# A change to a kernel

A Trainium2 kernel in raw Bass. Each change is traced through the code before it is run; then its result is given, and at the end why.

## The inputs

From the reference program:

~~~python
kernel_name = 'mk_conv_preact_d2_conv_nchw256_f65ef7'
~~~

The reference program's inputs, by name, type and shape:

~~~text
x: float32 [2, 256, 64, 64]
L0_conv_qkv_w: float32 [768, 256]
L0_conv_height_rel: float32 [127, 64]
L0_conv_width_rel: float32 [127, 64]
L1_conv_to_seq_w: float32 [256, 256]
L1_conv_to_seq_b: float32 [256]
L1_conv_in_proj_w: float32 [1024, 256]
L1_conv_conv_w: float32 [512, 4]
L1_conv_conv_b: float32 [512]
L1_conv_x_proj_w: float32 [48, 512]
L1_conv_dt_proj_w: float32 [512, 16]
L1_conv_dt_proj_b: float32 [512]
L1_conv_A_log: float32 [512, 16]
L1_conv_D: float32 [512]
L1_conv_out_proj_w: float32 [256, 512]
L1_conv_from_seq_w: float32 [256, 256]
L1_conv_from_seq_b: float32 [256]
~~~

## The kernel

This version passes the check below. Parts that the changes do not touch are left out, as marked.

~~~python
from contextlib import ExitStack
import concourse.bass as bass
from concourse import mybir
F32 = mybir.dt.float32
F32R = mybir.dt.float32r
ALU = mybir.AluOpType
ACT = mybir.ActivationFunctionType
AX = mybir.AxisListType
BATCH, C, HH, WW = 2, 256, 64, 64
L = HH * WW
P = 128
KT = C // P
EPS = 1e-5
HEADS, D = 4, 64
SCALE = float(D) ** -0.5
QB = 512
NB = L // QB
QT = QB // P
NKT = L // P
GK = 2
NG = NKT // GK
NCH = L // 512
REL = 2 * WW - 1
YQ = QB // WW
PREP_UNITS = 20
PREP_ACT, PREP_DVE, BLK_ACT = 28, 20, 3
DI, NS, DC, DR = 512, 16, 4, 16
DB = DI // P
T = 512
NC = L // T
GN_DVE = 25
def stand_apart(e, passed):
    e.sem_inc(passed, 1)
def group_norm(nc, role, e, gi, xn, loaded, s, t):
# ... lines 35 to 68 left out
GN_STATS, GN_ALL = 18, 2 * 25 - 4
def gn_stats(nc, e, b, xn, loaded, s, t):
    e.wait_ge(loaded, 16 * b + 16)
    for k in range(KT):
        for j in range(L // 512):
            nc.vector.bn_stats(t["st"][:, k, j, :], xn[:, k, j * 512:(j + 1) * 512]).then_inc(s["gn_dve"], 1)
    e.wait_ge(s["gn_dve"], b * GN_STATS + 16)
    for k in range(KT):
        nc.vector.bn_aggr(t["mv"][:, k, :], t["st"][:, k, :, :].rearrange("p a b -> p (a b)")).then_inc(s["gn_dve"], 1)
# ... lines 78 to 104 left out
def gn_tiles(sb, layer):
    return {"st": sb(layer + "_gn_stats", [P, KT, L // 512, 6]), "mv": sb(layer + "_gn_meanvar", [P, KT, 2]),
            "mg": sb(layer + "_gn_group", [P, KT, 2]), "df": sb(layer + "_gn_diff", [P, KT]), "sq": sb(layer + "_gn_square", [P, KT]),
            "va": sb(layer + "_gn_var", [P, KT]), "sd": sb(layer + "_gn_sd", [P, KT]), "rs": sb(layer + "_gn_rstd", [P, KT])}
def attention_layer(nc, x, x1, w_qk, w_v, height_rel, width_rel, key_hot, pos_hot, identity, group_mean):
    with ExitStack() as ctx:
        def sb(name, shape, dt=F32):
            return ctx.enter_context(nc.sbuf_tensor(name, shape, dt))
        def sem(name):
            return ctx.enter_context(nc.semaphore(name))
# ... lines 115 to 134 left out
        gavg = sb("a_gavg", [P, P])
        col_max = sb("a_col_max", [P, QT, HH])
        row_sum = sb("a_row_sum", [P, QT, HH])
        q_max = sb("a_q_max", [P, QT])
        r_less = sb("a_r_less", [P, QT, 3 * D])
        rh = sb("a_rh", [P, QT, 66])
        ones = sb("a_ones", [P, D])
        weighed = sb("a_weighed", [D, QB])
        rec = sb("a_rec", [P, QT])
        x_res = sb("a_x_res", [D, 2, QB])
        t = gn_tiles(sb, "a")
        t["gavg"] = gavg
        sc = ctx.enter_context(nc.psum_tensor("a_scores", [P, 2, GK, QB], F32))
        mx = ctx.enter_context(nc.psum_tensor("a_mx", [P, 2, 512], F32))
        oa = ctx.enter_context(nc.psum_tensor("a_oa", [P, QB], F32))
        mi = ctx.enter_context(nc.psum_tensor("a_mi", [P, 512], F32))
        t["gps"] = mi
        rh_ps = mx[:, 0, 0:QT * 66].rearrange("p (t r) -> p t r", t=QT)
        s = {n: sem("a_" + n) for n in ("gn_dve", "gn_pe", "gn_act")}
        const_in, x_in, wh_in = (sem("a_" + n) for n in ("const_in", "x_in", "wh_in"))
        res_in, x1_out = ([sem(f"a_{n}{k}") for k in range(2)] for n in ("res_in", "x1_out"))
        ones_set, hot_in = sem("a_ones_set"), sem("a_hot_in")
        passed = t["passed"] = sem("a_passed")
        proj_mm, prep_act, prep_dve, prep_pool = (sem("a_" + n) for n in ("proj_mm", "prep_act", "prep_dve", "prep_pool"))
        first_act, blk_act, rh_dve = (sem("a_" + n) for n in ("first_act", "blk_act", "rh_dve"))
        blk_pool, mx_mm, mx_red, rh_mm, sum_dve, max_dve, rp_dve, tr_mm, hi_act, lo_dve = (
            sem("a_" + n) for n in ("blk_pool", "mx_mm", "mx_red", "rh_mm", "sum_dve", "max_dve", "rp_dve", "tr_mm",
                                    "hi_act", "lo_dve"))
        score_mm, exp_act, lo_p, sum_pool, pv_mm, half_dve, oa_read, total_mm, rec_dve, spread_mm, norm_dve, out_pool = (
            sem("a_" + n) for n in ("score_mm", "exp_act", "lo_p", "sum_pool", "pv_mm", "half_dve", "oa_read", "total_mm",
                                    "rec_dve", "spread_mm", "norm_dve", "out_pool"))
        EXP0, LO0, SUM0 = 4, 2, 2
        def exp_count(B, g, which):
            return EXP0 + 2 * (B * NG + g) + which
        MAX_AT = {g: list(range(3 * (g - 1), min(3 * (g - 1) + 3, QT * NCH))) for g in range(1, 12)}
        N_CONST = 5
        def unit_bank(u):
            return sc[:, (u % 4) // 2, u % 2, :]
        def main_blocks(e, body):
            body(0, 0, 0, 2)
            body(0, 1, 1, 2)
            with e.Fori(1, NB // 2 - 1) as ii:
                body(ii, 0, 2, 2)
                body(ii, 1, 2, 2)
            body(NB // 2 - 1, 0, 2, 1)
            body(NB // 2 - 1, 1, 2, 0)
        block = ctx.enter_context(nc.Block())
        @block.sync
        def _(sp):
# ... lines 184 to 186 left out
            with sp.Fori(0, BATCH) as b:
                sp.wait_ge(proj_mm, b * (HEADS * PREP_UNITS))
                sp.dma_start(xn[:, :, :], x[bass.ds(b, 1), :, :].rearrange("o (k p) l -> (o p) k l", p=P)).then_inc(x_in, 16)
                with sp.Fori(0, HEADS) as h:
                    H = b * HEADS + h
                    sp.wait_ge(proj_mm, H * PREP_UNITS)
                    for k in range(KT):
                        for role in range(2):
                            sp.dma_start(w_head[:, k, 1 - role, :], w_qk[k * P:(k + 1) * P, bass.ds(h, 1), role, :]
                                         .rearrange("p o d -> p (o d)")).then_inc(wh_in, 16)
                    for i in range(NB):
                        sp.wait_ge(x1_out[i % 2], H * (8 * NB) + 16 * (i // 2))
                        sp.dma_start(x_res[:, i % 2, :], x[bass.ds(b, 1), bass.ds(h * D, D), i * QB:(i + 1) * QB]
                                     .rearrange("o c l -> (o c) l")).then_inc(res_in[i % 2], 16)
            for k in range(2):
                sp.wait_ge(x1_out[k], 8 * BATCH * HEADS * NB)
        @block.gpsimd
        def _(pool):
# ... lines 205 to 209 left out
            def q_low(H, i, sl, sums_done):
                B = H * NB + i
                pool.wait_ge(sum_pool, SUM0 + sums_done)
                pool.wait_ge(first_act, 3 * B + 2)
                stand_apart(pool, passed)
                nc.gpsimd.tensor_tensor(m_lo[0:D, sl, :], q_all[:, bass.ds(i * QB, QB)], m_hi[0:D, sl, :], ALU.subtract).then_inc(blk_pool, 1)
                pool.wait_ge(blk_pool, B + 1)
            with pool.Fori(0, BATCH) as b:
                with pool.Fori(0, HEADS) as h:
                    H = b * HEADS + h
# ... lines 220 to 224 left out
                    def finish(done, i, sl):
                        pool.wait_ge(norm_dve, done)
                        pool.wait_ge(res_in[sl], H * (8 * NB) + 8 * (i - sl) + 16)
                        stand_apart(pool, passed)
                        nc.gpsimd.tensor_tensor(x_res[:, sl, :], weighed[:, :], x_res[:, sl, :], ALU.add).then_inc(out_pool, 1)
                        pool.wait_ge(out_pool, done)
                        pool.dma_start(x1[bass.ds(b, 1), bass.ds(h * D, D), bass.ds(i * QB, QB)].rearrange("o c l -> (o c) l"),
                                       x_res[:, sl, :]).then_inc(x1_out[sl], 16)
                    def body(ii, sl, before, after):
                        i = 2 * ii + sl
                        B = H * NB + i
                        for g in range(1, NG):
                            pool.wait_ge(exp_act, exp_count(B, g, 1))
                            if g == 1:
                                if before:
                                    pool.wait_ge(total_mm, B - 1)
                                nc.gpsimd.tensor_tensor(p_sum[:, sl, :, :], probs[:, 0, :, :], probs[:, 1, :, :],
                                                        ALU.add).then_inc(sum_pool, 2)
                                if after:
                                    q_low(H, i + 1, 1 - sl, B * NG + 2)
                            else:
                                pool.wait_ge(sum_pool, SUM0 + B * NG + g)
                                nc.gpsimd.tensor_tensor(p_sum[:, sl, :, :], p_sum[:, sl, :, :], probs[:, g % 2, :, :],
                                                        ALU.add).then_inc(sum_pool, 1)
                            if g == 7 and before:
                                finish(B, i - 1, 1 - sl)
                        if not after:
                            finish(B + 1, i, sl)
                    main_blocks(pool, body)
        @block.scalar
        def _(act):
            act.sem_inc(exp_act, EXP0)
            def first_operands(H, i, sl):
                blk = bass.ds(i * QB, QB)
                act.wait_ge(rh_mm, H * NB + i)
                nc.scalar.activation(q_blk[:, :], q_all[:, blk], ACT.Copy).then_inc(first_act, 1)
                nc.scalar.activation(m_hi[0:D, sl, :], q_all[:, blk], ACT.Copy).then_inc(first_act, 1)
                nc.scalar.activation(m_hi[D:P, sl, :], w_all[D:P, blk], ACT.Copy).then_inc(first_act, 1)
            def other_operand(i, sl, n):
                blk = bass.ds(i * QB, QB)
                dst, src = ((m_lo[D:P, sl, :], q_all[:, blk]), (m_pos[0:D, sl, 0, :], w_all[0:D, blk]),
                            (m_pos[0:D, sl, 1, :], w_all[0:D, blk]))[n]
                nc.scalar.activation(dst, src, ACT.Copy).then_inc(blk_act, 1)
            with act.Fori(0, BATCH) as b:
                group_norm(nc, "scalar", act, b, xn, x_in, s, t)
                with act.Fori(0, HEADS) as h:
                    H = b * HEADS + h
                    for u in range(NCH):
                        act.wait_ge(proj_mm, H * PREP_UNITS + u + 1)
                        cols = slice(u * 512, (u + 1) * 512)
                        nc.scalar.activation(k_hl[0:D, cols], unit_bank(u)[0:D, :], ACT.Copy, scale=SCALE).then_inc(prep_act, 1)
                        nc.scalar.activation(q_all[:, cols], unit_bank(u)[D:P, :], ACT.Copy).then_inc(prep_act, 1)
                    for u in range(8, 16):
                        act.wait_ge(proj_mm, H * PREP_UNITS + u + 1)
                        nc.scalar.activation(w_all[D:P, :].rearrange("p (y x) -> p x y", x=WW)[:, 8 * (u - 8):8 * (u - 7), :],
                                             unit_bank(u)[D:P, :].rearrange("p (x y) -> p x y", x=8), ACT.Copy).then_inc(prep_act, 1)
                    act.wait_ge(prep_act, H * PREP_ACT + 24)
                    first_operands(H, 0, 0)
                    act.wait_ge(prep_dve, H * PREP_DVE + 16)
                    for n in range(3):
                        other_operand(0, 0, n)
                    for u in range(16, 20):
                        act.wait_ge(proj_mm, H * PREP_UNITS + u + 1)
                        nc.scalar.activation(v_hl[:, 8 * (u - 16):8 * (u - 15), 0:D],
                                             unit_bank(u).rearrange("p (t d) -> p t d", t=8), ACT.Copy).then_inc(prep_act, 1)
                    def r_hi(B, sl):
                        act.wait_ge(tr_mm, B + 1)
                        nc.scalar.activation(m_pos[D:P, sl, :, :], mx[D:P, :, :], ACT.Copy).then_inc(hi_act, 1)
                    first_operands(H, 1, 1)
                    r_hi(H * NB, 0)
                    def body(ii, sl, before, after):
                        i = 2 * ii + sl
                        B = H * NB + i
                        for g in range(NG):
                            act.wait_ge(score_mm, B * NG + g + 1)
                            act.wait_ge(lo_p, LO0 + B * NG + g - 1)
                            act.wait_ge(sum_pool, SUM0 + B * NG + g - 1)
                            nc.scalar.activation(probs[:, g % 2, :, :], sc[:, g % 2, :, :], ACT.Exp).then_inc(exp_act, 1)
                            nc.scalar.activation(p_hi[:, g % 4, :, :], sc[:, g % 2, :, :], ACT.Exp).then_inc(exp_act, 1)
                            if after and 1 <= g <= 3:
                                other_operand(i + 1, 1 - sl, g - 1)
                            if after and g == 13:
                                r_hi(B + 1, 1 - sl)
                            if after == 2 and g == NG - 1:
                                first_operands(H, i + 2, sl)
                    main_blocks(act, body)
        @block.vector
        def _(dve):
            dve.sem_inc(lo_p, LO0)
            with dve.Fori(0, BATCH) as b:
                group_norm(nc, "vector", dve, b, xn, x_in, s, t)
                with dve.Fori(0, HEADS) as h:
                    H = b * HEADS + h
                    for u in range(NCH):
                        dve.wait_ge(prep_act, H * PREP_ACT + 2 * u + 1)
                        cols = slice(u * 512, (u + 1) * 512)
                        nc.vector.scalar_tensor_tensor(out=k_hl[D:P, cols], in0=unit_bank(u)[0:D, :], scalar=SCALE,
                                                       in1=k_hl[0:D, cols], op0=ALU.mult, op1=ALU.subtract).then_inc(prep_dve, 1)
                    for u in range(8, 16):
                        dve.wait_ge(prep_act, H * PREP_ACT + 8 + u + 1)
                        hi, lo = (w_all[r, :].rearrange("p (y x) -> p x y", x=WW)[:, 8 * (u - 8):8 * (u - 7), :]
                                  for r in (slice(D, P), slice(0, D)))
                        nc.vector.tensor_tensor(lo, unit_bank(u)[D:P, :].rearrange("p (x y) -> p x y", x=8), hi,
                                                ALU.subtract).then_inc(prep_dve, 1)
                    def height_copy(B):
                        dve.wait_ge(rh_mm, B + 1)
                        nc.vector.tensor_copy(rh[:, :, 0:HH + 1], rh_ps[:, :, 0:HH + 1]).then_inc(rh_dve, 1)
                    def column_max(B, ks):
                        for k in ks:
                            qt, c = divmod(k, NCH)
                            dve.wait_ge(mx_mm, B * (QT * NCH) + k + 1)
                            nc.vector.tensor_reduce(col_max[:, qt, c * 8:(c + 1) * 8],
                                                    mx[:, k % 2, :].rearrange("p (y x) -> p y x", x=WW), AX.X, ALU.max).then_inc(mx_red, 1)
                    def less_max(B):
                        dve.wait_ge(rh_dve, B + 1)
                        dve.wait_ge(mx_red, B * (QT * NCH) + QT * NCH)
                        for half in range(2):
                            r = slice(half * D, half * D + D)
                            nc.vector.tensor_tensor(row_sum[r, :, :], rh[r, :, 1 - half:1 - half + HH], col_max[r, :, :], ALU.add).then_inc(sum_dve, 1)
                        dve.wait_ge(sum_dve, 2 * B + 2)
                        nc.vector.tensor_reduce(q_max[:, :], row_sum[:, :, :], AX.X, ALU.max).then_inc(max_dve, 1)
                        dve.wait_ge(max_dve, B + 1)
                        for half in range(2):
                            r = slice(half * D, half * D + D)
                            for kh in range(2):
                                c0 = 1 - half + kh * 32
                                nc.vector.tensor_tensor(r_less[r, :, D + kh * D:2 * D + kh * D].rearrange("p t (a y) -> p t a y", a=2),
                                                        rh[r, :, c0:c0 + 32].unsqueeze(2).to_broadcast([D, QT, 2, 32]),
                                                        q_max[r, :].unsqueeze(2).unsqueeze(3).to_broadcast([D, QT, 2, 32]),
                                                        ALU.subtract).then_inc(rp_dve, 1)
                    def r_lo(B, sl):
                        dve.wait_ge(hi_act, B + 1)
                        nc.vector.tensor_tensor(m_pos[96:P, sl, :, :], mx[96:P, :, :], m_pos[96:P, sl, :, :], ALU.subtract).then_inc(lo_dve, 1)
                    def low_probs(B, g):
                        dve.wait_ge(exp_act, exp_count(B, g, 2))
                        nc.vector.tensor_tensor(p_lo[:, g % 4, :, :], probs[:, g % 2, :, :], p_hi[:, g % 4, :, :],
                                                ALU.subtract).then_inc(lo_p, 1)
                    def take_weighed(done):
                        dve.wait_ge(pv_mm, done * NG)
                        dve.wait_ge(out_pool, done - 1)
                        nc.vector.tensor_copy(weighed[:, :], oa[D:P, :]).then_inc(half_dve, 1)
                        dve.wait_ge(half_dve, done)
                        nc.vector.tensor_tensor(weighed[:, :], oa[0:D, :], weighed[:, :], ALU.add).then_inc(oa_read, 1)
                    def invert_totals(done):
                        dve.wait_ge(total_mm, done)
                        nc.vector.reciprocal(rec[:, :], mi[:, 0:QT]).then_inc(rec_dve, 1)
                    def normalise(done):
                        dve.wait_ge(spread_mm, done)
                        dve.wait_ge(oa_read, done)
                        nc.vector.tensor_tensor(weighed[:, :], weighed[:, :], mi[0:D, :], ALU.mult).then_inc(norm_dve, 1)
                    height_copy(H * NB)
                    for u in range(16, 20):
                        column_max(H * NB, range((u - 16) * NCH, (u - 15) * NCH))
                        dve.wait_ge(prep_act, H * PREP_ACT + 8 + u + 1)
                        v8 = v_hl[:, 8 * (u - 16):8 * (u - 15), :]
                        nc.vector.tensor_tensor(v8[:, :, D:P], unit_bank(u).rearrange("p (t d) -> p t d", t=8), v8[:, :, 0:D],
                                                ALU.subtract).then_inc(prep_dve, 1)
                    less_max(H * NB)
                    r_lo(H * NB, 0)
                    def body(ii, sl, before, after):
                        i = 2 * ii + sl
                        B = H * NB + i
                        for g in range(NG):
                            if after and g == 1:
                                height_copy(B + 1)
                            if after:
                                column_max(B + 1, MAX_AT.get(g, []))
                            if after and g == 12:
                                less_max(B + 1)
                            if g >= 1:
                                low_probs(B, g - 1)
                            elif before:
                                low_probs(B - 1, NG - 1)
                            if before and g == 1:
                                take_weighed(B)
                            if before and g == 3:
                                invert_totals(B)
                            if before and g == 5:
                                normalise(B)
                            if after and g == 14:
                                r_lo(B + 1, 1 - sl)
                        if not after:
                            low_probs(B, NG - 1)
                            take_weighed(B + 1)
                            invert_totals(B + 1)
                            normalise(B + 1)
                    main_blocks(dve, body)
        @block.tensor
        def _(pe):
            pe.wait_ge(const_in, 16 * N_CONST)
            pe.wait_ge(hot_in, 32)
            pe.wait_ge(ones_set, 2)
            with pe.Fori(0, BATCH) as b:
                group_norm(nc, "tensor", pe, b, xn, x_in, s, t)
                pe.wait_ge(s["gn_dve"], b * GN_DVE + GN_DVE)
                stand_apart(pe, passed)
                with pe.Fori(0, HEADS) as h:
                    H = b * HEADS + h
                    pe.wait_ge(wh_in, H * 64 + 64)
                    pe.wait_ge(exp_act, exp_count(H * NB, -1, 2))
                    def bank_free(u):
                        if u >= 4:
                            if u < 12:
                                pe.wait_ge(prep_act, H * PREP_ACT + 2 * (u - 4) + 2)
                            pe.wait_ge(prep_dve, H * PREP_DVE + u - 4 + 1)
                    for u in range(NCH):
                        bank_free(u)
                        for k in range(KT):
                            mm = nc.tensor.matmul(unit_bank(u), w_head[:, k, :, :].rearrange("p a d -> p (a d)"),
# ... lines 434 to 436 left out
                    for u in range(8, 16):
                        bank_free(u)
                        stand_apart(pe, passed)
                        for j in range(8):
                            xq = (u - 8) * 8 + j
                            mm = nc.tensor.matmul(unit_bank(u)[D:P, j * HH:(j + 1) * HH], wrel[:, WW - 1 - xq:2 * WW - 1 - xq],
                                                  q_all[:, :].rearrange("p (y x) -> p x y", x=WW)[:, xq, :], start=True, stop=True)
                        mm.then_inc(proj_mm, 1)
                    def value_tile(u, j):
                        tok = slice(((u - 16) * 8 + j) * P, ((u - 16) * 8 + j + 1) * P)
                        for k in range(KT):
                            mm = nc.tensor.matmul(unit_bank(u)[:, j * D:(j + 1) * D], xn[:, k, tok],
                                                  w_val[:, k, bass.ds(h * D, D)], start=(k == 0), stop=(k == KT - 1))
                        if j == 7:
                            mm.then_inc(proj_mm, 1)
                    def height_logits(B, i):
                        pe.wait_ge(first_act, 3 * B + 1)
                        pe.wait_ge(lo_dve, B)
                        for qt in range(QT):
                            win = hrel[:, bass.ds(WW - 2 - 2 * qt - i * YQ, HH + 1)]
                            mm = nc.tensor.matmul(rh_ps[:, qt, 0:HH + 1], q_blk[:, qt * P:(qt + 1) * P], win, start=True, stop=True)
                        mm.then_inc(rh_mm, 1)
                    def max_scores(B, sl, k):
                        qt, c = divmod(k, NCH)
                        if k == 0:
                            pe.wait_ge(first_act, 3 * B + 3)
                            pe.wait_ge(rh_dve, B + 1)
                        elif k >= 2:
                            pe.wait_ge(mx_red, B * (QT * NCH) + k - 1)
                        nc.tensor.matmul(mx[:, k % 2, :], m_hi[:, sl, qt * P:(qt + 1) * P], k_pos[:, c * 512:(c + 1) * 512],
                                         start=True, stop=True).then_inc(mx_mm, 1)
                    def turn(B):
                        pe.wait_ge(rp_dve, 4 * B + 4)
                        for half in range(2):
                            for qt in range(QT):
                                mm = nc.tensor.transpose(mx[:, half, qt * P:(qt + 1) * P], r_less[:, qt, half * D:half * D + P], ident[:, :])
                        mm.then_inc(tr_mm, 1)
                    def scores(B, g, j, sl):
                        kt = g * GK + j
                        keys = slice(kt * P, (kt + 1) * P)
                        half, kp = divmod(kt, NKT // 2)
                        if j == 0:
                            pe.wait_ge(exp_act, exp_count(B, g - 2, 2))
                        nc.tensor.matmul(sc[:, g % 2, j, :], k_pos[:, keys], m_hi[:, sl, :], start=True, stop=False)
                        nc.tensor.matmul(sc[:, g % 2, j, :], k_hl[:, keys], m_lo[:, sl, :], start=False, stop=False)
                        mm = nc.tensor.matmul(sc[:, g % 2, j, :], pos[:, kp * P:(kp + 1) * P], m_pos[:, sl, half, :],
                                              start=False, stop=True)
                        if j == GK - 1:
                            mm.then_inc(score_mm, 1)
                    def weigh(B, g, part):
                        if part == 0:
                            pe.wait_ge(exp_act, exp_count(B, g, 2))
                            if g == 0:
                                pe.wait_ge(oa_read, B)
                        else:
                            pe.wait_ge(lo_p, LO0 + B * NG + g + 1)
                        for j in range(GK):
                            kt = g * GK + j
                            mm = nc.tensor.matmul(oa[:, :], v_hl[:, kt, :], (p_hi, p_lo)[part][:, g % 4, j, :],
                                                  start=(kt == 0 and part == 0), stop=(kt == NKT - 1 and part == 1))
                        if part == 1:
                            mm.then_inc(pv_mm, 1)
                    def totals(done, sl):
                        pe.wait_ge(sum_pool, SUM0 + done * NG)
                        pe.wait_ge(norm_dve, done - 1)
                        for qt in range(QT):
                            for j in range(GK):
                                mm = nc.tensor.matmul(mi[:, qt:qt + 1], p_sum[:, sl, j, qt * P:(qt + 1) * P], ones[:, 0:1],
                                                      start=(j == 0), stop=(j == GK - 1))
                        mm.then_inc(total_mm, 1)
                    def spread(done):
                        pe.wait_ge(rec_dve, done)
                        for qt in range(QT):
                            mm = nc.tensor.matmul(mi[0:D, qt * P:(qt + 1) * P], rec[:, qt:qt + 1].to_broadcast([P, D]), ident[:, :],
                                                  start=True, stop=True)
                        mm.then_inc(spread_mm, 1)
                    height_logits(H * NB, 0)
                    pe.wait_ge(prep_pool, H * NCH + NCH)
                    for u in range(16, 20):
                        bank_free(u)
                        for j in range(8):
                            max_scores(H * NB, 0, (u - 16) * NCH + j)
                            value_tile(u, j)
                    turn(H * NB)
                    pe.wait_ge(prep_dve, H * PREP_DVE + PREP_DVE)
                    stand_apart(pe, passed)
                    def body(ii, sl, before, after):
                        i = 2 * ii + sl
                        B = H * NB + i
                        pe.wait_ge(lo_dve, B + 1)
                        pe.wait_ge(blk_act, B * BLK_ACT + BLK_ACT)
                        pe.wait_ge(blk_pool, B + 1)
                        stand_apart(pe, passed)
                        for g in range(NG):
                            ks = list(MAX_AT.get(g, [])) if after else []
                            def one_max():
                                if ks:
                                    max_scores(B + 1, 1 - sl, ks.pop(0))
                            back = (B, g - 2) if g >= 2 else (B - 1, NG - 2 + g) if before else None
                            scores(B, g, 0, sl)
                            one_max()
                            scores(B, g, 1, sl)
                            if after and g == 0:
                                height_logits(B + 1, i + 1)
                            if back:
                                weigh(*back, 0)
                            one_max()
                            if back:
                                weigh(*back, 1)
                            one_max()
                            if before and g == 2:
                                totals(B, 1 - sl)
                            if before and g == 4:
                                spread(B)
                            if after and g == 13:
                                turn(B + 1)
                        if not after:
                            for g in (NG - 2, NG - 1):
                                weigh(B, g, 0)
                                weigh(B, g, 1)
                            totals(B + 1, sl)
                            spread(B + 1)
                    main_blocks(pe, body)
def mamba_layer(nc, x1, out, w_to, b_to, w_in, conv_w, conv_b, w_x, w_dt, b_dt, a_log, d_skip, w_out, w_from, b_from,
                identity, group_mean, pick):
    with ExitStack() as ctx:
        def sb(name, shape, dt=F32):
            return ctx.enter_context(nc.sbuf_tensor(name, shape, dt))
        def sem(name):
            return ctx.enter_context(nc.semaphore(name))
# ... lines 567 to 582 left out
        RING = 4
# ... lines 584 to 597 left out
        yp = ctx.enter_context(nc.psum_tensor("m_yp", [P, DB, T], F32))
        wk = ctx.enter_context(nc.psum_tensor("m_wk", [P, 4, T], F32))
        s = {n: sem("m_" + n) for n in ("gn_dve", "gn_pe", "gn_act")}
        passed = sem("m_passed")
# ... lines 602 to 612 left out
        NCHUNK = BATCH * NC
        FRONT = {1: ["SEQ0", "SEQ1"], 4: ["U0", "U1"], 5: ["U2", "U3"], 6: ["Z0", "Z1"], 7: ["Z2", "Z3"], 10: ["XD"],
                 11: ["DT0", "DT1", "DT2", "DT3"]}
        POST = {2: ["OUT0", "OUT1"], 3: ["FROM0", "FROM1"]}
        def order(front, post, states, first_bc):
            units = []
            for n in range(NS):
                if states and n + 1 < NS + (1 if front else 0):
                    units += [f"B{(n + 1) % NS}", f"C{(n + 1) % NS}"]
                units += (FRONT.get(n, []) if front else []) + (POST.get(n, []) if post else [])
            return units + (["B0", "C0"] if first_bc else [])
        ORDER = {"pro": order(True, False, False, True), "first": order(True, False, True, False),
                 "mid": order(True, True, True, False), "last": order(False, True, True, False),
                 "epi": order(False, True, False, False)}
        def act_reads(name):
            return name[:2] != "SE" and name[:2] != "FR"
        def dve_reads(name):
            return name[:2] in ("SE", "FR", "XD")
        class Place:
            def __init__(self, kind, CH):
                self.kind, self.CH = kind, CH
            def before(self, reads):
                def n(kind):
                    return sum(reads(x) for x in ORDER[kind])
                if self.kind == "pro":
                    return 0
                if self.kind == "first":
                    return n("pro")
                if self.kind == "epi":
                    return n("pro") + n("first") + (NCHUNK - 2) * n("mid") + n("last")
                return n("pro") + n("first") + (self.CH - 1) * n("mid")
            def upto(self, name, reads):
                units = ORDER[self.kind]
                return self.before(reads) + sum(reads(x) for x in units[:units.index(name) + 1])
            def mm(self, name):
                return self.upto(name, lambda x: True)
            def act(self, name):
                return self.upto(name, act_reads)
            def dve(self, name):
                return self.upto(name, dve_reads)
            def bank(self, name):
                return wk[:, ORDER[self.kind].index(name) % 4, :]
        def at_least(e, sem_, value):
            if isinstance(value, int) and value <= 0:
                return
            e.wait_ge(sem_, value)
        def chunks(e, body):
            last = NC // 2 - 1
            for b in range(BATCH):
                for q in range(2):
                    body("first" if b == 0 and q == 0 else "mid", b, q, b * NC + q, q)
                with e.Fori(1, last) as cc:
                    for q in range(2):
                        body("mid", b, 2 * cc + q, 2 * cc + (b * NC + q), q)
                for q in range(2):
                    c = 2 * last + q
                    body("last" if b == BATCH - 1 and q == 1 else "mid", b, c, b * NC + c, q)
        def chunk_of(tensor, b, c, off):
            if isinstance(c, int):
                b, c = divmod(b * NC + c + off, NC)
                return tensor[b, :, c * T:(c + 1) * T].rearrange("(k p) l -> p k l", p=P)
            return tensor[b, :, bass.ds((c + off) * T, T)].rearrange("(k p) l -> p k l", p=P)
# ... lines 675 to 678 left out
        def _(sp):
            sp.dma_start(xn_all, x1[0, :, :].rearrange("(k p) l -> p k l", p=P)).then_inc(all_in, 16)
            for dst, src in consts:
                sp.dma_start(dst[tuple(slice(None) for _ in dst.shape)], src).then_inc(const_in, 16)
            sp.dma_start(s_dt[4 * NS:5 * NS, :], w_dt).then_inc(const_in, 16)
            sp.dma_start(x_in_t[:, :, :], chunk_of(x1, 0, 0, 0)).then_inc(xc_in, 16)
# ... lines 685 to 690 left out
            def body(kind, b, c, CH, q):
                at = Place(kind, CH)
                if kind != "last" and not (isinstance(CH, int) and CH + 2 >= NCHUNK):
                    sp.wait_ge(wk_mm, at.mm("SEQ1"))
                    sp.dma_start(x_in_t[:, :, :], chunk_of(x1, b, c, 2)).then_inc(xc_in, 16)
                if kind != "first":
                    sp.wait_ge(wk_dve, at.dve("FROM1"))
                    sp.dma_start(chunk_of(out, b, c, -1), x_res[:, :, :]).then_inc(out_out, 16)
                    sp.wait_ge(out_out, CH * 16)
                    sp.dma_start(x_res[:, :, :], chunk_of(x1, b, c, 0)).then_inc(res_in, 16)
# ... lines 701 to 707 left out
            def low_part(CH):
                pool.wait_ge(one_dve, CH + 1)
                nc.gpsimd.tensor_tensor(low_e[:, :, :], low_e[:, :, :], e_abs[:, :, :], ALU.subtract).then_inc(low_pool, 1)
            def gate(CH, q):
                pool.wait_ge(yd_dve, (CH + 1) * DB)
                nc.gpsimd.tensor_tensor(y[:, :, :], y[:, :, :], z_act[:, q, :, :], ALU.mult).then_inc(y_pool, 1)
            low_part(0)
            def body(kind, b, c, CH, q):
                at = Place(kind, CH)
                pool.wait_ge(du_dve, CH + 1)
                for n in range(NS):
                    if n == 0:
                        b_ready = Place("pro", 0).act("B0") if kind == "first" else at.before(act_reads) - 1
                    else:
                        b_ready = at.act(f"B{n}")
                    pool.wait_ge(wk_act, b_ready)
                    at_least(pool, y_mm, CH * NS + n - (RING - 1))
                    nc.gpsimd.tensor_tensor(ring[:, n % RING, :, :], du[:, :, :],
                                            bc_all[:, n % 2, 0:1, :].to_broadcast([P, DB, T]), ALU.mult).then_inc(dbu, 1)
                    if n == 1 and kind != "first":
                        gate(CH - 1, 1 - q)
                    if n == 13 and kind != "last":
                        low_part(CH + 1)
# ... lines 731 to 769 left out
            def copy_row(at, n, k, CH):
                name = f"{'BC'[k]}{n % NS}"
                act.wait_ge(wk_mm, at.mm(name))
                at_least(act, (dbu, hc_done)[k], CH * NS + n - 1)
                nc.scalar.activation(bc_all[:, n % 2, k, :], at.bank(name), ACT.Copy).then_inc(wk_act, 1)
# ... lines 775 to 779 left out
            def body(kind, b, c, CH, q):
                at = Place(kind, CH)
                act.wait_ge(delta_dve, CH + 1)
                act.wait_ge(a_dve, 1)
                for n in range(NS):
                    at_least(act, scan, CH * (NS * DB) + (n - 1) * DB)
                    for k in range(DB):
                        nc.scalar.activation(d_a[:, n % 2, k, :], delta[:, k, :], ACT.Exp, scale=a_neg[:, k, n:n + 1]).then_inc(da_act, 1)
                    if n + 1 < NS or kind != "last":
                        for k in range(2):
                            copy_row(at, n + 1, k, CH)
                    if kind != "last":
                        front(at, n, CH + 1, 1 - q)
                    if kind != "first":
                        post(at, n)
            def post(at, n):
                if n == 2:
                    for k in range(KT):
                        act.wait_ge(wk_mm, at.mm(f"OUT{k}"))
                        nc.scalar.activation(o_in[:, k, :], at.bank(f"OUT{k}"), ACT.Copy).then_inc(wk_act, 1)
# ... lines 800 to 802 left out
        def _(dve):
            dve.wait_ge(a_act, 1)
            nc.vector.tensor_scalar(a_neg[:, :, :], a_exp[:, :, :], -1.0, None, ALU.mult).then_inc(a_dve, 1)
            for b in range(BATCH):
                gn_stats(nc, dve, b, xn_all, all_in, s, tiles[b])
# ... lines 808 to 811 left out
            def front(at, n, CH, q, b):
# ... lines 813 to 817 left out
                if n == 1:
                    for k in range(KT):
                        dve.wait_ge(wk_mm, at.mm(f"SEQ{k}"))
                        nc.vector.tensor_scalar(seq[:, k, :], at.bank(f"SEQ{k}"), s_bto[:, k:k + 1], None, ALU.add).then_inc(wk_dve, 1)
                if 5 <= n < 5 + DB:
                    k = n - 5
# ... lines 824 to 850 left out
            def seam(CH, q):
                at_least(dve, da_act, CH * (NS * DB))
                at_least(dve, dbu, CH * NS)
                dve.wait_ge(sum_dve, CH + 1)
                dve.wait_ge(v_act, (CH + 1) * DB)
                nc.vector.tensor_tensor(delta[:, :, :], relu_v[:, :, :], log_e[:, :, :], ALU.add).then_inc(delta_dve, 1)
                dve.wait_ge(delta_dve, CH + 1)
                nc.vector.tensor_tensor(du[:, :, :], delta[:, :, :], u_act[:, q, :, :], ALU.mult).then_inc(du_dve, 1)
            def skip(CH, q):
                dve.wait_ge(y_mm, (CH + 1) * NS)
                for k in range(DB):
                    nc.vector.scalar_tensor_tensor(out=y[:, k, :], in0=u_act[:, q, k, :], scalar=s_d[:, k:k + 1],
                                                   in1=yp[:, k, :], op0=ALU.mult, op1=ALU.add).then_inc(yd_dve, 1)
            def residual(at, CH):
                dve.wait_ge(res_in, 16 * CH + 16)
                for k in range(KT):
                    dve.wait_ge(wk_mm, at.mm(f"FROM{k}"))
                    nc.vector.scalar_tensor_tensor(out=x_res[:, k, :], in0=at.bank(f"FROM{k}"), scalar=s_bfrom[:, k:k + 1],
                                                   in1=x_res[:, k, :], op0=ALU.add, op1=ALU.add).then_inc(wk_dve, 1)
# ... lines 870 to 872 left out
            def body(kind, b, c, CH, q):
                at = Place(kind, CH)
                if isinstance(CH, int) and CH % NC == 0 and CH > 0:
                    dve.wait_ge(st_dve, CH * NS)
                    nc.vector.memset(state[:, :, :], 0.0).then_inc(state0, 1)
                for n in range(NS):
                    r = n % RING
                    dve.wait_ge(dbu, CH * NS + n + 1)
                    if n == 0:
                        at_least(dve, st_dve, CH * NS)
                        dve.wait_ge(state0, b + 1)
                    for k in range(DB):
                        dve.wait_ge(da_act, CH * (NS * DB) + n * DB + k + 1)
                        nc.vector.tensor_tensor_scan(ring[:, r, k, :], d_a[:, n % 2, k, :], ring[:, r, k, :],
                                                     state[:, k, n:n + 1], ALU.mult, ALU.add).then_inc(scan, 1)
                    dve.wait_ge(scan, CH * (NS * DB) + (n + 1) * DB)
                    nc.vector.tensor_copy(state[:, :, n], ring[:, r, :, T - 1]).then_inc(st_dve, 1)
                    if n == 0 and kind != "first":
                        skip(CH - 1, 1 - q)
                    if kind != "last":
                        front(at, n, CH + 1, 1 - q, (b + 1 if c == NC - 1 else b) if isinstance(c, int) else b)
                    dve.wait_ge(st_dve, CH * NS + n + 1)
                    if n == 0:
                        c_ready = Place("pro", 0).act("C0") if kind == "first" else at.before(act_reads)
                    else:
                        c_ready = at.act(f"C{n}")
                    dve.wait_ge(wk_act, c_ready)
                    nc.vector.tensor_tensor(ring[:, r, :, :], ring[:, r, :, :],
                                            bc_all[:, n % 2, 1:2, :].to_broadcast([P, DB, T]), ALU.mult).then_inc(hc_done, 1)
                    if n == 3 and kind != "first":
                        residual(at, CH - 1)
                if kind != "last":
                    seam(CH + 1, 1 - q)
# ... lines 906 to 909 left out
        def _(pe):
# ... lines 911 to 914 left out
            pe.wait_ge(s["gn_dve"], GN_ALL)
            def bank_free(at, name):
                units = ORDER[at.kind]
                i = units.index(name)
                if i < 4:
                    at_least(pe, wk_act, at.before(act_reads))
                    at_least(pe, wk_dve, at.before(dve_reads))
                elif dve_reads(units[i - 4]):
                    pe.wait_ge(wk_dve, at.dve(units[i - 4]))
                else:
                    pe.wait_ge(wk_act, at.act(units[i - 4]))
            def project(at, name, w, m, src, k_tiles):
                bank_free(at, name)
                for k in range(k_tiles):
                    mm = nc.tensor.matmul(at.bank(name), w[:, k, m * P:(m + 1) * P], src(k), start=(k == 0), stop=(k == k_tiles - 1))
                mm.then_inc(wk_mm, 1)
# ... lines 931 to 955 left out
            def post(at, n, CH):
                if n == 2:
                    pe.wait_ge(y_pool, CH + 1)
                    for m in range(KT):
                        project(at, f"OUT{m}", s_out, m, lambda k: y[:, k, :], DB)
                if n == 3:
                    pe.wait_ge(wk_act, at.act("OUT1"))
                    for m in range(KT):
                        project(at, f"FROM{m}", s_from, m, lambda k: o_in[:, k, :], KT)
            def copy_rows(at, n, q):
                for k in range(2):
                    name = f"{'BC'[k]}{n % NS}"
                    bank_free(at, name)
                    nc.tensor.matmul(at.bank(name), s_pick[:, k * NS + n % NS, :], bc[:, q, :], start=True, stop=True).then_inc(wk_mm, 1)
# ... lines 970 to 974 left out
            def body(kind, b, c, CH, q):
                at = Place(kind, CH)
                def add_up(n):
                    pe.wait_ge(hc_done, CH * NS + n + 1)
                    if n == 0:
                        at_least(pe, yd_dve, CH * DB)
                    for k in range(DB):
                        mm = nc.tensor.matmul(yp[:, k, :], ident[:, :], ring[:, n % RING, k, :], start=(n == 0), stop=(n == NS - 1))
                    mm.then_inc(y_mm, 1)
                for n in range(NS):
                    if n + 1 < NS:
                        copy_rows(at, n + 1, q)
                    elif kind != "last":
                        pe.wait_ge(wk_dve, at.dve("XD"))
                        copy_rows(at, n + 1, 1 - q)
                    if kind != "last":
                        front(at, n, CH + 1, 1 - q)
                    if kind != "first":
                        post(at, n, CH - 1)
                    if n >= 1:
                        add_up(n - 1)
                add_up(NS - 1)
# ... lines 997 to 999 left out
ATT_IN = ["w_qk", "w_v", "height_rel", "width_rel", "key_hot", "pos_hot", "identity", "group_mean"]
MAM_IN = ["w_to", "b_to", "w_in", "conv_w", "conv_b", "w_x", "w_dt", "b_dt", "a_log", "d_skip", "w_out", "w_from", "b_from",
# ... lines 1002 to 1010 left out
    def rows(v):
        return np.ascontiguousarray(np.swapaxes(v.reshape(v.shape[0] // P, P, *v.shape[1:]), 0, 1))
# ... lines 1013 to 1041 left out
def kernel(**inputs):
# ... lines 1043 to 1047 left out
    dram = {n: nc.dram_tensor(n, v.shape, mybir.dt.from_np(v.dtype), kind="ExternalInput").ap() for n, v in arrays.items()}
    x1 = nc.dram_tensor("x1", [BATCH, C, L], F32).ap()
    out = nc.dram_tensor("out", [BATCH, C, L], F32, kind="ExternalOutput").ap()
# ... lines 1051 to 1055 left out
~~~

## The check

Each version is built for the chip and then run in the instruction-level simulator with its race detector on. The run must end, and the outputs must be finite and agree with the reference within bounds. A version can fail by a data race, a semaphore race, a deadlock, NaN or inf, wrong values, a read of memory that it has not written, or a refusal by the build. The simulator fills memory that was never written with NaN and refuses most reads of bytes that still belong to an earlier tile. The race detector takes semaphore waits and drains, with what follows from them, as order. Queue order serves between TensorE's matmuls and transposes, except in the row-tile case below; on another engine it does not order a compute instruction's write after an earlier compute instruction's read, whatever the distance. It also counts as data races, when nothing orders them, two engines on one PSUM bank and 32-partition quadrant, reads included; two matmuls from different row tiles of one tiling mode into one bank and quadrant; and two Pool instructions in which different Q7 cores both read or both write the same 16 partitions, the cores being counted from each operand's start partition. A wait on an engine's compute instruction covers its earlier compute instructions. Most reads of SBUF or PSUM bytes last written under another tensor's name are refused, padding included.

## Change 1, to the kernel above

~~~diff
--- before.py
+++ after.py
@@ -166,7 +166,10 @@
         EXP0, LO0, SUM0 = 4, 2, 2
         def exp_count(B, g, which):
             return EXP0 + 2 * (B * NG + g) + which
-        MAX_AT = {g: list(range(3 * (g - 1), min(3 * (g - 1) + 3, QT * NCH))) for g in range(1, 12)}
+        MAX_COUNT = (0,2,2,3,3,3,3,3,3,3,3,4,0,0,0,0)
+        MAX_AT = [range(sum(MAX_COUNT[:g]), sum(MAX_COUNT[:g + 1])) for g in range(NG)]
+        LAST_WEIGHED = ((NG - 3, NG - 2), (NG - 1,), ())
+        HEIGHT_AT, HEIGHT_COPY_AT, LESS_AT, TURN_AT, R_HI_AT, R_LO_AT, TAKE_AT = 0, 1, 12, 14, 14, 15, 1
         N_CONST = 5
         def unit_bank(u):
             return sc[:, (u % 4) // 2, u % 2, :]
@@ -283,15 +286,19 @@
                     act.wait_ge(prep_dve, H * PREP_DVE + 16)
                     for n in range(3):
                         other_operand(0, 0, n)
-                    for u in range(16, 20):
+                    def value_hi(u):
                         act.wait_ge(proj_mm, H * PREP_UNITS + u + 1)
                         nc.scalar.activation(v_hl[:, 8 * (u - 16):8 * (u - 15), 0:D],
                                              unit_bank(u).rearrange("p (t d) -> p t d", t=8), ACT.Copy).then_inc(prep_act, 1)
                     def r_hi(B, sl):
                         act.wait_ge(tr_mm, B + 1)
                         nc.scalar.activation(m_pos[D:P, sl, :, :], mx[D:P, :, :], ACT.Copy).then_inc(hi_act, 1)
+                    value_hi(16)
+                    value_hi(17)
                     first_operands(H, 1, 1)
+                    value_hi(18)
                     r_hi(H * NB, 0)
+                    value_hi(19)
                     def body(ii, sl, before, after):
                         i = 2 * ii + sl
                         B = H * NB + i
@@ -303,7 +310,7 @@
                             nc.scalar.activation(p_hi[:, g % 4, :, :], sc[:, g % 2, :, :], ACT.Exp).then_inc(exp_act, 1)
                             if after and 1 <= g <= 3:
                                 other_operand(i + 1, 1 - sl, g - 1)
-                            if after and g == 13:
+                            if after and g == R_HI_AT:
                                 r_hi(B + 1, 1 - sl)
                             if after == 2 and g == NG - 1:
                                 first_operands(H, i + 2, sl)
@@ -373,36 +380,41 @@
                         dve.wait_ge(oa_read, done)
                         nc.vector.tensor_tensor(weighed[:, :], weighed[:, :], mi[0:D, :], ALU.mult).then_inc(norm_dve, 1)
                     height_copy(H * NB)
-                    for u in range(16, 20):
-                        column_max(H * NB, range((u - 16) * NCH, (u - 15) * NCH))
+                    def value_lo(u):
                         dve.wait_ge(prep_act, H * PREP_ACT + 8 + u + 1)
                         v8 = v_hl[:, 8 * (u - 16):8 * (u - 15), :]
                         nc.vector.tensor_tensor(v8[:, :, D:P], unit_bank(u).rearrange("p (t d) -> p t d", t=8), v8[:, :, 0:D],
                                                 ALU.subtract).then_inc(prep_dve, 1)
+                    column_max(H * NB, range(16))
+                    value_lo(16)
+                    column_max(H * NB, range(16, 32))
                     less_max(H * NB)
+                    value_lo(17)
+                    value_lo(18)
                     r_lo(H * NB, 0)
+                    value_lo(19)
                     def body(ii, sl, before, after):
                         i = 2 * ii + sl
                         B = H * NB + i
                         for g in range(NG):
-                            if after and g == 1:
+                            if after and g == HEIGHT_COPY_AT:
                                 height_copy(B + 1)
                             if after:
-                                column_max(B + 1, MAX_AT.get(g, []))
-                            if after and g == 12:
-                                less_max(B + 1)
+                                column_max(B + 1, MAX_AT[g])
+                            if after and g == R_LO_AT:
+                                r_lo(B + 1, 1 - sl)
                             if g >= 1:
                                 low_probs(B, g - 1)
                             elif before:
                                 low_probs(B - 1, NG - 1)
-                            if before and g == 1:
+                            if before and g == TAKE_AT:
                                 take_weighed(B)
+                            if after and g == LESS_AT:
+                                less_max(B + 1)
                             if before and g == 3:
                                 invert_totals(B)
                             if before and g == 5:
                                 normalise(B)
-                            if after and g == 14:
-                                r_lo(B + 1, 1 - sl)
                         if not after:
                             low_probs(B, NG - 1)
                             take_weighed(B + 1)
@@ -512,14 +524,19 @@
                         mm.then_inc(spread_mm, 1)
                     height_logits(H * NB, 0)
                     pe.wait_ge(prep_pool, H * NCH + NCH)
-                    for u in range(16, 20):
+                    for u in (16, 17):
                         bank_free(u)
                         for j in range(8):
-                            max_scores(H * NB, 0, (u - 16) * NCH + j)
+                            for k in range(2):
+                                max_scores(H * NB, 0, 2 * (8 * (u - 16) + j) + k)
                             value_tile(u, j)
+                    bank_free(18)
+                    for j in range(8):
+                        value_tile(18, j)
                     turn(H * NB)
-                    pe.wait_ge(prep_dve, H * PREP_DVE + PREP_DVE)
-                    stand_apart(pe, passed)
+                    bank_free(19)
+                    for j in range(8):
+                        value_tile(19, j)
                     def body(ii, sl, before, after):
                         i = 2 * ii + sl
                         B = H * NB + i
@@ -528,30 +545,31 @@
                         pe.wait_ge(blk_pool, B + 1)
                         stand_apart(pe, passed)
                         for g in range(NG):
-                            ks = list(MAX_AT.get(g, [])) if after else []
+                            ks = list(MAX_AT[g]) if after else []
                             def one_max():
                                 if ks:
                                     max_scores(B + 1, 1 - sl, ks.pop(0))
-                            back = (B, g - 2) if g >= 2 else (B - 1, NG - 2 + g) if before else None
+                            if not before and g == 1:
+                                pe.wait_ge(prep_dve, H * PREP_DVE + PREP_DVE)
+                                stand_apart(pe, passed)
+                            back = [(B, g - 3)] if g >= 3 else [(B - 1, n) for n in LAST_WEIGHED[g]] if before else []
                             scores(B, g, 0, sl)
                             one_max()
                             scores(B, g, 1, sl)
-                            if after and g == 0:
+                            if after and g == HEIGHT_AT:
                                 height_logits(B + 1, i + 1)
-                            if back:
-                                weigh(*back, 0)
-                            one_max()
-                            if back:
-                                weigh(*back, 1)
-                            one_max()
+                            for part in range(2):
+                                for group in back:
+                                    weigh(*group, part)
+                                one_max()
                             if before and g == 2:
                                 totals(B, 1 - sl)
                             if before and g == 4:
                                 spread(B)
-                            if after and g == 13:
+                            if after and g == TURN_AT:
                                 turn(B + 1)
                         if not after:
-                            for g in (NG - 2, NG - 1):
+                            for g in (NG - 3, NG - 2, NG - 1):
                                 weigh(B, g, 0)
                                 weigh(B, g, 1)
                             totals(B + 1, sl)
~~~

### Trace

1. The diff in order.
 - Constants: `MAX_AT` becomes a list over 16 groups cut from `MAX_COUNT`. `LAST_WEIGHED` and seven position names are new.
 - ScalarE preparation: `value_hi(u)` is interleaved with `first_operands` and `r_hi` (sc banks, `v_hl`, `prep_act`). In the block, `r_hi` moves from group 13 to 14.
 - VectorE preparation: `value_lo` is interleaved with `column_max`, `less_max` and `r_lo`. In the block, `r_lo` moves from 14 to 15 and goes before `low_probs`; `less_max` goes after it.
 - TensorE preparation: two max scores per value tile in units 16 and 17, then unit 18, `turn`, unit 19. The wait on all of `prep_dve` leaves the preparation.
 - TensorE block: that wait comes back at g=1 of the first block. Weighing lags three groups. `turn` moves to 14, and the final drain covers three groups.

2. `MAX_COUNT`. NG = 32/2 = 16 and the tuple has 16 entries: 0, 2, 2, eight 3s, 4, four 0s. The sum is 4 + 24 + 4 = 32 = QT*NCH. `MAX_AT[1]` = {0,1}, `MAX_AT[2]` = {2,3}, `MAX_AT[3]` = {4,5,6}, `MAX_AT[10]` = {25,26,27}, `MAX_AT[11]` = {28,29,30,31}. VectorE is to reduce every index. How many TensorE issues is taken up in step 7.

3. Preparation, bank reuse. Units 16 to 19 use sc[0,0], sc[0,1], sc[1,0], sc[1,1]. Does the first block's `scores(B, 0, ...)` overwrite units 16 and 17 before they are read, now that the full `prep_dve` wait comes later? The body begins with `pe.wait_ge(lo_dve, B + 1)`. On VectorE, `r_lo(H * NB, 0)` follows `value_lo(16)`, `(17)` and `(18)`, and a wait on an instruction covers its earlier ones. Each `value_lo` waited for the matching `value_hi` through `prep_act` (H*28 + 25, 26, 27), so ScalarE's reads are covered too. Units 18 and 19 sit in the g=1 banks, and there `pe.wait_ge(prep_dve, H * PREP_DVE + PREP_DVE)` stands before the scores. The reuse is ordered.

4. Preparation, cycles. For H=0, TensorE issues scores 0 to 15 with unit 16, needing `mx_red` up to 14. VectorE reduces 0 to 15, then `value_lo(16)` needs `prep_act` 25, which needs `proj_mm` 17, already on its way. Scores 16 to 31 follow with unit 17. Then `less_max` gives `rp_dve` 4. Unit 18 needs only `prep_dve` 15, and `turn` needs `rp_dve` 4. ScalarE runs `value_hi(18)` (`proj_mm` 19) before `r_hi`; VectorE runs `value_lo(18)` before `r_lo`; unit 19 follows `turn` on all three engines. Totals are 24+4 = 28 and 16+4 = 20, as the constants say. No cycle arises. `first_operands(H, 1, 1)` still waits on `rh_mm`, so `q_blk` has been read by block 0's height logits first.

5. Weighing three groups late. `p_hi` and `p_lo` have four slots. Could ScalarE write slot g%4 while group g-4 is still being weighed? TensorE weighs g-4 in iteration g-1, before `scores(B, g, ...)`. ScalarE waits for `score_mm` B*16+g+1, which covers that weighing, and VectorE's `p_lo` write follows through `exp_act`. Across blocks, groups 13 and 14 are weighed at g=0 and group 15 at g=1, ahead of the scores that free slots 1, 2 and 3; group 12 goes at iteration 15. The ring holds. `weigh(B, 0, 0)` at g=3 waits `oa_read` B, which `take_weighed` raises after `pv_mm` B*16, reached at g=1. Without a predecessor the list is empty until g=3, and the last block drains 13, 14 and 15, so 16 increments of `pv_mm` per block remain.

6. `turn` at 14, `r_hi` at 14, `r_lo` at 15. ScalarE's g=15 exponentials need `lo_p` for group 13, which VectorE gives at iteration 14, before `r_lo`. With all 32 maxima present this order would not block. The next `height_logits` writes mx after `lo_dve`, which closes the bank.

7. How many max scores TensorE issues per group. In the block, `ks = list(MAX_AT[g])`, and each `one_max()` does one `ks.pop(0)`. The calls are one after `scores(B, g, 0, sl)` and one at the end of each trip of `for part in range(2):`, outside the loop over `group`. That is three calls whatever the length of `back`.
 - g=1: two indices, two pops, the third call empty.
 - g=5: three indices, three pops.
 - g=11: four indices 28 to 31, three pops: 28, 29, 30. Index 31 stays in `ks`.
 - g=12: `ks` is rebuilt from an empty range.
 Is 31 issued anywhere else? The only other `max_scores` calls are in the preparation, for block H*NB. So block 1's index 31 is never issued.

8. Following the missing score, with H=0, block 0, `after` = 2. The preparation raised `mx_mm` to 32 and block 0 raises it by 31 to 63. VectorE at g=11 runs `column_max(1, MAX_AT[11])`; for k=31 it waits `mx_mm` ≥ 1*32 + 31 + 1 = 64. This wait stands before `low_probs(0, 10)`, so `lo_p` stays at LO0 + 10 = 12.
 - ScalarE at g=12 waits `lo_p` ≥ 2 + 12 - 1 = 13 and stops.
 - GpSimd at g=12 waits `exp_act` for group 12 and stops.
 - TensorE gets to g=13. Its back group is 10, and `weigh(0, 10, 1)` waits `lo_p` ≥ 2 + 10 + 1 = 13 and stops.
 The next possible `mx_mm` increment comes from TensorE in block 1, beyond this wait. VectorE waits for TensorE and TensorE for VectorE.

9. Could something be met earlier? Before that point the changed code is the preparation and groups 0 to 11 of block 0, and on TensorE also group 12 and group 13 up to its stop, found ordered in steps 3 to 5. In mx, score k+2 waits `mx_red` for k, the height logits wait `lo_dve`, score 0 waits `rh_dve` and `turn` waits `rp_dve`, so no bank is shared unordered. The left-out part of `group_norm` is not changed by the diff.

10. Weighing. One fault was found, and no schedule avoids it: the first block with a successor asks for four maxima in group 11 where three calls exist. It depends on no timing, and the builder's unrolled instructions already lack the increment. No race was found ahead of it. The run is expected to stop with VectorE waiting for `mx_mm` 64 at 63.

Verdict before the run: it deadlocks (chance of passing: 3 in 100).

### Result

The version deadlocked.

~~~text
DeadlockException: Deadlock detected!
simulate(): machine quiescent with 10 timeline(s) still parked — deadlock:
  Core 0: DVE waits for PE, PE waits for DVE.
  The program has branches, so an instruction said to be still to come may never run.
  Core 0: DVE is stuck at I-2740 (TensorReduce, kernel.py:343): a_mx_mm (Sem121) is 63 and must be >= 64. PE I-4375 (Matmult, kernel.py:478) adds 1 on each pass of its loop, and PE is stuck in that loop at I-4984; 186 more instructions would add to it.
  Core 0: PE is stuck at I-4984 (Matmult, kernel.py:507): a_lo_p (Sem132) is 12 and must be >= 13. DVE I-2548 (TensorTensor, kernel.py:367) adds 1 on each pass of its loop, and DVE is stuck in that loop at I-2740; 95 more instructions would add to it.
  Core 0: PL is stuck at I-365 (RegisterAlu, just before kernel.py:250): a_exp_act (Sem131) is 28 and must be >= 29. ACT I-1426 (Activation, kernel.py:309) adds 1 on each pass of its loop, and ACT is stuck in that loop at I-1512; 191 more instructions would add to it.
  Core 0: SP is stuck at I-19902 (FusedRegOps, just before kernel.py:202): a_x1_out0 (Sem108) is 0 and must be >= 16. PL I-494 (DMACopy, kernel.py:234) would add 16, but comes 41 instructions after I-365, where PL is stuck; 2 more instructions would add to it.
  Core 0: ACT is stuck at 
~~~

## Trying a fix

Steps 7 and 8 found this fault: `a_mx_mm` 63 of 64 is index 31, and `a_lo_p` 12 of 13 closes the cycle. A repair must fit every group into three `one_max` calls while keeping 32 maxima; group 2 has a spare call, so only `MAX_COUNT` changes.

~~~diff
--- before.py
+++ after.py
@@ -167,5 +167,5 @@
         def exp_count(B, g, which):
             return EXP0 + 2 * (B * NG + g) + which
-        MAX_COUNT = (0,2,2,3,3,3,3,3,3,3,3,4,0,0,0,0)
+        MAX_COUNT = (0,2,3,3,3,3,3,3,3,3,3,3,0,0,0,0)
         MAX_AT = [range(sum(MAX_COUNT[:g]), sum(MAX_COUNT[:g + 1])) for g in range(NG)]
         LAST_WEIGHED = ((NG - 3, NG - 2), (NG - 1,), ())
~~~

The tuple keeps 16 entries and sums to 2 + 10*3 = 32, with no entry above three, so both engines walk the same indices and finish at group 11, before `less_max` at 12. Group 2's third score waits only for a reduction VectorE makes in that group. The remaining risk is a fault in the late groups, at `turn`, `r_hi` and `r_lo`, or in the final drain, none of which has run yet; the counts there close. Chance of passing: 88 in 100.

The patched version passed the check.

The run confirms that the patch cures the fault: each group now fits the three calls, and all 32 scores are issued. It was not run on a chip. The try's "must fit every group into three `one_max` calls" is too strong: by the code, a fourth call in each group would also issue index 31. Nothing of the change is given up; group 2 now lists one score more and group 11 one fewer.

## Why change 1 failed

Every wait needs enough increments that can come without the waiting engine's own later work; this follows from the code and the message. Before the change, `MAX_AT` gave no group more than three indices, as many as `one_max()` has calls. A chip would hang too: the Trainium skill's page on debugging hangs names unsatisfiable semaphore waits as a cause (not run).

The trace in hindsight. The forecast before the first run was right. Step 7 decided it by counting calls against indices, and step 8 derived the waits that the message prints for VectorE, TensorE and GpSimd, with the counts for the first two. The failing run settles that the first head's preparation and block 0, up to VectorE's wait in group 11, run without an earlier stop. What step 6 says of `turn` and `r_hi` in group 14 and `r_lo` in group 15 was not reached in that run, but the patched version keeps those positions and passed. Steps 7 and 8 rested on no left-out lines; the `proj_mm` counts of step 4 and the four slots of step 5 lean on lines that are left out.

To carry over. When a schedule of work per group becomes a hand-written table, compare each entry with the number of issuing calls in that group's loop on the producing engine, and check that the producer can reach each count the consumer waits for without work that needs that wait to pass.
